# A change to a kernel

A Trainium2 kernel in raw Bass. Each change is traced through the code before it is run; then its result is given, and at the end why.

## The inputs

The reference program's inputs, by name, type and shape:

~~~text
L0_attn_x: float32 [2, 2048, 256]
L0_attn_Wq: float32 [2, 128, 256]
L0_attn_Wk: float32 [128, 256]
L0_attn_Wv: float32 [128, 256]
L0_attn_Wo: float32 [256, 256]
L0_ffn_Wg: float32 [256, 8]
L0_ffn_bg: float32 [8]
L0_ffn_Wt: float32 [256, 1]
L0_ffn_bt: float32 [1]
L0_ffn_W1: float32 [8, 256, 1024]
L0_ffn_b1: float32 [8, 1024]
L0_ffn_W2: float32 [8, 1024, 256]
L0_ffn_b2: float32 [8, 256]
L0_c: float32 [2, 256]
L0_wmod: float32 [256, 1536]
~~~

## The kernel

This version passes the check below. Parts that the changes do not touch are left out, as marked.

~~~python
from contextlib import ExitStack
import concourse.bass as bass
from concourse import mybir
F32 = mybir.dt.float32
F32R = mybir.dt.float32r
ALU = mybir.AluOpType
ACT = mybir.ActivationFunctionType
AX_X = mybir.AxisListType.X
P = 128
B, T, D = 2, 2048, 256
HS, NH = 128, 2
E, FF = 8, 1024
KD = D // P
NT = T // P
TILES = B * NT
FT = FF // P
UNIT = 4
UTOK = UNIT * P
UNITS = TILES // UNIT
QKV = (NH + 2) * HS
ROT = (NH + 1) * HS
SCALE = float(HS) ** -0.5
EPS = 1e-5
# ... lines 24 to 29 stand in the diff
    return (t + 2) // 2
def blocks_of(t, g):
    return range(2 * g, min(2 * g + 2, t + 1))
def chunks_of(t):
    return t // 4 + 1
# ... lines 35 to 40 stand in the diff
    kinds["N"] = [("N", t, h) for t in range(NT) for h in range(NH)]
    for k in ("T", "PV"):
        kinds[k] = [(k, t, g) for t in range(NT) for g in range(groups_of(t))]
    return kinds
STAGES = stages_by_kind()
AT = {stage: n + 1 for stages in STAGES.values() for n, stage in enumerate(stages)}
TOTAL = {kind: len(stages) for kind, stages in STAGES.items()}
def parts_of(stage):
    kind, t, g = stage
    head, chunk = divmod(g, 4)
# ... lines 51 to 53 left out
        after = [("rotT", t, 0, "DVE")]
# ... lines 55 to 85 left out
    if kind == "rope":
        return [("POOL", 1900, [("qkv", t, 0, "ACT"), ("rope", t - 1, 0, "DVE")]),
                ("DVE", 540, [("rope", t, 0, "POOL"), ("rotT", t - 1, 0, "PE")])]
    if kind == "rotT":
# ... lines 90 to 95 stand in the diff
                ("POOL", 180, [("norm", t, 0, "DVE")]),
                ("ACT", 330, [("norm", t, 0, "POOL")])]
# ... lines 98 to 102 left out
    if kind == "normT":
        before = [("hT", t + 1, 0, "POOL"), ("h2", t - 4, 0, "POOL"), ("gate", t - 4, 0, "PE")]
# ... lines 105 to 110 left out
PATIENCE = {'E': 100, 'h2': -200, 'gate': -400, 'qkv': -200, 'normT': -100, 'hT': -300, 'rstd': -1600, 'PV': 300, 'norm': -400, 'rope': 100, 'O': -300, 'xn': 300}
PASS_ON = 150
def order_stages(patience):
# ... lines 114 to 124 left out
    while heads:
        best = None
        for (engine, kind), i in heads.items():
# ... lines 128 to 145 left out
        _, engine, kind, stage, start, length, bank = best
# ... lines 147 to 155 left out
ORDER, _ = order_stages(PATIENCE)
def turns(kinds, banks):
    bank, before, last = {}, {}, [None] * banks
    for n, stage in enumerate(stage for stage in ORDER["PE"] if stage[0] in kinds):
        bank[stage], before[stage] = n % banks, last[n % banks]
        last[n % banks] = stage
# ... lines 162 to 168 stand in the diff
    outer = ExitStack()
    with outer:
        def sem(name):
            return outer.enter_context(nc.semaphore(name))
        def psum(name, shape):
            return outer.enter_context(nc.psum_tensor(name, shape, F32))
        def keep(name, shape, dt=F32):
            return outer.enter_context(nc.sbuf_tensor(name, shape, dt))
        score_ps = psum("score_ps", [P, 4, 512])
        tr_ps = psum("tr_ps", [P, 2, 512])
        o_ps = psum("o_ps", [P, 512])
        m_ps = psum("m_ps", [P, 512])
        h2_hi = keep("h2_hi", [P, KD, TILES * P], F32R)
# ... lines 182 to 193 stand in the diff
        s_pre_a = sem("s_pre_a")
        s_pre_d = sem("s_pre_d")
        s_pre_p = sem("s_pre_p")
        s_batch = sem("s_batch")
        pe_S, pe_T, pe_PV = sem("pe_S"), sem("pe_T"), sem("pe_PV")
        pe_qkv, pe_rotT, pe_Y, pe_gate = sem("pe_qkv"), sem("pe_rotT"), sem("pe_Y"), sem("pe_gate")
# ... lines 200 to 202 left out
        act_rot, act_h2, act_ln, act_rstd = sem("act_rot"), sem("act_h2"), sem("act_ln"), sem("act_rstd")
        dve_M, dve_top, dve_N = sem("dve_M"), sem("dve_top"), sem("dve_N")
        dve_sum = sem("dve_sum")
        dve_T, dve_O, dve_rot = sem("dve_T"), sem("dve_O"), sem("dve_rot")
        dve_logits, act_hf = sem("dve_logits"), sem("act_hf")
        dve_recip, dve_y0, dve_x1 = sem("dve_recip"), sem("dve_y0"), sem("dve_x1")
# ... lines 209 to 222 stand in the diff
        g_done = sem("g_done")
        down_done, dve_first, dve_evict = sem("down_done"), sem("dve_first"), sem("dve_evict")
        act_evict, pool_first, pool_evict = sem("act_evict"), sem("pool_first"), sem("pool_evict")
        pool_scaled, pool_out = sem("pool_scaled"), sem("pool_out")
        l_x1 = [sem(f"l_x1_{i}") for i in range(2)]
        s_out = [sem(f"s_out{i}") for i in range(2)]
        def wait_alone(eng, *waits):
            waits = [(w, v if isinstance(v, int) else eng.to_reg(v)) for w, v in waits]
            eng.wait_ge(l_ident, 16)
            for w in waits:
                eng.wait_ge(*w)
        attention = ExitStack()
        with attention:
            def sb(name, shape, dt=F32):
# ... lines 237 to 249 stand in the diff
            wo_raw, wo_ga = sb("wo_raw", [P, NH, D]), sb("wo_ga", [P, NH, D])
# ... lines 251 to 257 stand in the diff
            mod_b = sb("mod_b", [P, 4, KD])
            x_sb = sb("x_sb", [P, XS, D])
# ... lines 260 to 270 left out
            var_eps, ln_v, rs0, rs1, rs2, rs3, rstd = (sb(n, [P, 2]) for n in (
                "var_eps", "ln_v", "rs0", "rs1", "rs2", "rs3", "rstd"))
# ... lines 273 to 279 stand in the diff
            @block.sync
            def _(sp):
                sp.dma_start(ident_sb[:], ident).then_inc(l_ident, 16)
                sp.dma_start(c_cols[:], c).then_inc(l_c, 16)
                sp.dma_start(wmod_raw, wmod.rearrange("(k p) n -> p k n", p=P)).then_inc(l_wmod, 16)
                sp.dma_start(wqkv_raw, wqkvT.rearrange("(k p) n -> p k n", p=P)).then_inc(l_wqkv, 16)
                sp.dma_start(wo_raw[:], woT.rearrange("(h p) n -> p h n", p=P)).then_inc(l_wo, 16)
# ... lines 287 to 304 stand in the diff
                return s_x[t % XS], b * (per * 16) + (t // XS + 1) * 16
            @block.tensor
            def _(pe):
                pe.wait_ge(l_wmod, 16)
# ... lines 309 to 334 left out
                with pe.Fori(0, B) as b:
                    pe.wait_ge(s_batch, b * 4 + 4)
                    for stage in ORDER["PE"]:
# ... lines 338 to 358 left out
                        elif kind == "T":
                            pe.wait_ge(*done(act_E, b, "E", t, 4 + g // 2))
                            t_bank_free(b, stage)
                            for j in blocks_of(t, g):
# ... lines 363 to 369 stand in the diff
                            pe.wait_ge(*done(dve_T, b, "T", t, g))
                            if g == 0:
                                if t > 0:
                                    pe.wait_ge(*done(dve_O, b, "O", t - 1))
                                if ok(t - 3):
                                    pe.wait_ge(*done(dve_logits, b, "gate", t - 3))
# ... lines 376 to 434 left out
            def _(act):
# ... lines 436 to 438 left out
                with act.Fori(0, B) as b:
                    for kind, t, g in ORDER["ACT"]:
                        if kind == "E":
                            h, chunk = g // 4, g % 4
                            act.wait_ge(*done(dve_N, b, "N", t, h))
                            if ok(t - 2):
                                act.wait_ge(*done(pe_T, b, "T", t - 2, groups_of(t - 2) - 1))
                            if ok(t - 4):
                                act.wait_ge(*done(dve_x1, b, "Y", t - 4))
# ... lines 448 to 454 stand in the diff
                        elif kind == "T":
                            n = len(blocks_of(t, g)) * NH * P
                            slot = AT["T", t, g] % 2
                            act.wait_ge(*done(pe_T, b, "T", t, g))
                            before = AT["T", t, g] - 2
# ... lines 460 to 494 left out
                        elif kind == "normT":
# ... lines 496 to 503 left out
                            for i, tile in enumerate((t + 2, t - 3)):
                                if ok(tile):
                                    for k in range(KD):
                                        c0 = (i * KD + k) * P
                                        last = nc.scalar.activation(
# ... lines 509 to 514 stand in the diff
                                                 ACT.Copy).then_inc(act_h2, 1)
                    batch_end(act, b)
            @block.vector
            def _(dve):
                made = [0]
                def step(ins):
                    made[0] += 1
                    ins.then_inc(s_pre_d, 1)
                    dve.wait_ge(s_pre_d, made[0])
# ... lines 524 to 543 left out
                step(nc.vector.scalar_tensor_tensor(ga_rows[:], gates_raw[:, :, 0:D], 1.0, gates_abs[:, :, 0:D],
                                                    ALU.subtract, ALU.mult))
# ... lines 546 to 551 stand in the diff
                                            ga_rows[:, bass.ds(b, 1), :].broadcast_to([P, NH, D]),
                                            ALU.mult).then_inc(s_batch, 1)
# ... lines 554 to 559 left out
                    for kind, t, g in ORDER["DVE"]:
                        if kind == "M":
                            h, chunk = g // 4, g % 4
                            dve.wait_ge(*done(pe_S, b, "S", t, g))
                            w = min(512, (t + 1) * P - chunk * 512)
                            nc.vector.reduce_max(top[:, h, chunk:chunk + 1], score_ps[:, chunk, 0:w],
                                                 axis=AX_X).then_inc(dve_M, 1)
# ... lines 567 to 573 left out
                        elif kind == "T":
# ... lines 575 to 577 left out
                            nc.vector.tensor_tensor(pT_lo[:, slot, 0:n], tr_ps[:, T_BANK[kind, t, g], 0:n],
                                                    pT_hi[:, slot, 0:n].bitcast(F32),
                                                    ALU.subtract).then_inc(dve_T, 1)
                        elif kind == "O":
                            dve.wait_ge(*done(act_O, b, "O", t))
                            nc.vector.tensor_tensor(o_lo[:], o_ps[:, 0:NH * P], o_hi[:].bitcast(F32),
# ... lines 584 to 591 stand in the diff
                            dve.wait_ge(*done(pool_cos, b, "rope", t))
# ... lines 593 to 595 left out
                            nc.vector.tensor_tensor(turned(rot, 0), turned(rot_c, 0), turned(rot_s, 1),
                                                    ALU.subtract).then_inc(dve_even, 1)
# ... lines 598 to 606 left out
                        elif kind == "Y":
                            if t > 0:
                                dve.wait_ge(*done(dve_x1, b, "Y", t - 1))
                            nc.vector.reduce_sum(sum_sb[:], sums[:, t % 4, :, 0:chunks_of(t)],
                                                 axis=AX_X).then_inc(dve_sum, 1)
# ... lines 612 to 652 left out
            def _(pool):
# ... lines 654 to 661 left out
                with pool.Fori(0, B) as b:
                    for kind, t, g in ORDER["POOL"]:
# ... lines 664 to 684 left out
                        elif kind == "rstd":
                            made = lambda n: done(pool_ln, b, "rstd", t, 0, 4, 4 - n)
# ... lines 687 to 696 left out
                        elif kind == "h2":
                            wait_alone(pool, done(act_h2, b, "h2", t))
                            tok = bass.ds(b * T + t * P, P)
                            nc.gpsimd.tensor_tensor(h2_lo[:, :, tok], hf[:, 1, :, :], h2_hi[:, :, tok].bitcast(F32),
                                                    ALU.subtract).then_inc(pool_h2, 1)
# ... lines 702 to 704 left out
        with mixture:
            def mx(name, shape, dt=F32, ctx=mixture):
# ... lines 707 to 834 stand in the diff
                "p (t d) -> p t d", t=UNIT) for i in range(2)]
# ... lines 836 to 847 left out
            AHEAD = 2
            def gate_of(e, t, j):
                return gates[:].rearrange("p t e -> p (t e)")[:, bass.ds(t * (UNIT * E) + (j * E + e), 1)]
            def wait_slot(eng, e, t, f):
                u = e * UNITS + t
                if f >= 4:
                    wait_alone(eng, (h_free, u * (FT - 1) + (f - 4) + 1 + 3))
                elif f == 3:
                    wait_alone(eng, (down_done, u * UNIT + 1))
                else:
                    wait_alone(eng, (h_free, u * (FT - 1) + f + 1))
# ... lines 859 to 870 stand in the diff
                            sp.wait_ge(pool_out, t)
                            sp.dma_start(of[:, (t - 1) * UNIT:t * UNIT, :],
                                         acc[:, (t - 1) * UNIT:t * UNIT, :]).then_inc(s_out[t % 2], 16)
                        if t < UNITS:
                            if t >= 2:
                                sp.wait_ge(pool_out, t - 1)
                            sp.dma_start(slabs[t % 2], x1_dram[:, t * UNIT:(t + 1) * UNIT, :]).then_inc(l_x1[t % 2], 16)
                    for s in s_out:
                        sp.wait_ge(s, UNITS // 2 * 16)
                @block.tensor
                def _(pe):
                    pe.sem_inc(h_free, 3)
                    pe.sem_inc(down_done, 1)
                    def up(e, par, t, f):
                        n = hidden(e, t, f)
                        pe.wait_ge(up_free, n + 1)
                        tok = bass.ds(t * UTOK, UTOK)
                        i = 0
                        for k in range(KD):
                            for w, h in ((w1_hi, h2_hi), (w1_hi, h2_lo), (w1_lo, h2_hi)):
                                last = nc.tensor.matmul(up_ps[f % 4], w[par][:, k, f * P:(f + 1) * P], h[:, k, tok],
                                                        start=(i == 0), stop=(i == 3 * KD - 1))
                                i += 1
                        last.then_inc(up_done, 1)
                    def down(e, par, t, f):
                        n = hidden(e, t, f)
                        pe.wait_ge(lo_done, n + 2 + 1)
                        for j in range(UNIT):
                            if f == 0:
                                u = e * UNITS + t
                                pe.wait_ge(*((dve_evict, 2 * u + j + 1) if j < 2 else (act_evict, 2 * u + j - 1)))
                            tok = slice(j * P, (j + 1) * P)
                            nc.tensor.matmul(down_ps[j], h_hi[:, f % 4, tok],
                                             w2_both[par][:, f, :, :].rearrange("p a d -> p (a d)"),
                                             start=(f == 0), stop=False)
                            last = nc.tensor.matmul(down_ps[j][:, 0:D], h_lo[:, f % 4, tok],
                                                    w2_both[par][:, f, 0, :], start=False, stop=(f == FT - 1))
                            if f == FT - 1:
                                last.then_inc(down_done, 1)
                        if f < FT - 1:
                            last.then_inc(h_free, 1)
                    def unit(e, par, t, following, last):
                        for f in range(FT):
                            if f + AHEAD < FT:
                                up(e, par, t, f + AHEAD)
                            elif following:
                                if following[1] != par and f + AHEAD == FT:
# ... lines 918 to 925 stand in the diff
                    act.sem_inc(up_free, 4)
                    act.sem_inc(act_evict, 2)
                    def gelu(e, par, t, f):
                        n = hidden(e, t, f)
                        wait_alone(act, (up_done, n + 1), (lo_done, n + 1))
                        bias = b1_cols[:, bass.ds(e * FT + f, 1)]
                        nc.scalar.activation(g_sb[:, f % 2, :], up_ps[f % 4], ACT.Gelu_apprx_tanh,
                                             bias=bias).then_inc(g_done, 1)
                        wait_slot(act, e, t, f)
                        nc.scalar.activation(h_hi[:, f % 4, :], up_ps[f % 4], ACT.Gelu_apprx_tanh,
                                             bias=bias).then_inc(up_free, 1)
                    def unit(e, par, t, following, last):
                        for f in range(AHEAD, FT):
                            gelu(e, par, t, f)
                        if following:
                            for f in range(AHEAD):
                                gelu(*following, f)
                        u = e * UNITS + t
                        for j in (2, 3):
# ... lines 945 to 950 stand in the diff
                @block.vector
                def _(dve):
                    dve.sem_inc(lo_done, 2)
                    dve.sem_inc(dve_evict, 2)
                    def low(e, par, t, f):
                        n = hidden(e, t, f)
                        dve.wait_ge(g_done, n + 1)
                        dve.wait_ge(up_free, n + 4 + 1)
# ... lines 959 to 973 stand in the diff
                            dve.wait_ge(dve_first, 2 * u + j + 1)
# ... lines 975 to 992 stand in the diff
                    def split(e, par, t):
# ... lines 994 to 1029 left out
def kernel(L0_attn_x, L0_attn_Wq, L0_attn_Wk, L0_attn_Wv, L0_attn_Wo, L0_ffn_Wg, L0_ffn_bg, L0_ffn_Wt, L0_ffn_bt,
# ... lines 1031 to 1036 left out
    heads = [A(L0_attn_Wq)[0][order], A(L0_attn_Wq)[1][order], A(L0_attn_Wk)[order], A(L0_attn_Wv)]
    theta = np.float32(10000.0) ** (np.float32(-2.0) * np.arange(0, HS, 2, dtype=np.float32) / np.float32(HS))
# ... lines 1039 to 1045 stand in the diff
        "woT": A(L0_attn_Wo).T,
        "wgt": np.concatenate([A(L0_ffn_Wg), A(L0_ffn_Wt)], axis=1),
# ... lines 1048 to 1053 left out
        "wmod": A(L0_wmod),
        "cos": np.cos(angles.astype(np.float64)).astype(np.float32),
# ... lines 1056 to 1062 stand in the diff
    args = [nc.dram_tensor(n, a.shape, mybir.dt.from_np(a.dtype), kind="ExternalInput").ap()
            for n, a in arrays.items()]
# ... lines 1065 to 1068 left out
~~~

## The check

Each version is built for the chip and then run in the instruction-level simulator with its race detector on. The run must end, and the outputs must be finite and agree with the reference within bounds. A version can fail by a data race, a semaphore race, a deadlock, NaN or inf, wrong values, a read of memory that it has not written, or a refusal by the build. The simulator fills memory that was never written with NaN and refuses most reads of bytes that still belong to an earlier tile.

## Change 1, to the kernel above

~~~diff
--- before.py
+++ after.py
@@ -24,6 +24,8 @@
 XS = 6
 NG = E + 1
 MAX_THRESHOLD = 0.125
+GT = NT // 2
+G1_STEPS, G2_STEPS = 2, 12
 def ok(t):
     return 0 <= t < NT
 def groups_of(t):
@@ -35,6 +37,7 @@
 def stages_by_kind():
     kinds = {k: [(k, t, 0) for t in range(NT)] for k in ("hT", "qkv", "rope", "rotT", "O", "Y", "gate", "h2")}
     kinds.update({k: [(k, s, 0) for s in range(-3, NT + 2)] for k in ("norm", "rstd", "xn")})
+    kinds.update({k: [(k, half, 0) for half in range(NT // GT)] for k in ("G1", "G2")})
     kinds["normT"] = [("normT", s, 0) for s in range(-2, NT + 3)]
     for k in ("S", "M", "E"):
         kinds[k] = [(k, t, 4 * h + c) for t in range(NT) for h in range(NH) for c in range(chunks_of(t))]
@@ -90,6 +93,11 @@
         return [("PE", 320, [("rope", t, 0, "DVE"), ("S", t - 2, 4 + chunks_of(t - 2) - 1, "PE")]),
                 ("ACT", 420, [("rotT", t, 0, "PE"), ("S", t - 2, 4 + chunks_of(t - 2) - 1, "PE")]),
                 ("DVE", 540, [("rotT", t, 0, "ACT")])]
+    if kind == "G1":
+        return [("DVE", 350, [("gate", t * GT + GT - 1, 0, "DVE"), ("G2", t - 1, 0, "DVE")]),
+                ("ACT", 560, [("G1", t, 0, "DVE")])]
+    if kind == "G2":
+        return [("DVE", 1700, [("G1", t, 0, "ACT")])]
     n = ok(t + 3) + ok(t - 2)
     if kind == "norm":
         return [("DVE", 410 * n + 200, [("xn", t - 1, 0, "DVE"), ("Y", t - 2, 0, "DVE")]),
@@ -162,7 +170,7 @@
     return bank, before
 T_BANK, T_BEFORE = turns(("T", "normT"), 2)
 _, M_BEFORE = turns(("qkv", "Y", "rotT"), 1)
-def adaln_block(nc, x, wqkvT, woT, wgt, bgt, w1, b1, w2, b2, c, wmod, cos, sin, ident, mask, lo_rows, out):
+def adaln_block(nc, x, wqkvT, woT, wgt, bgt, w1, b1, w2, b2, c, wmod, cos, sin, ident, mask, out):
     xf = x.rearrange("b (t p) d -> p (b t) d", p=P)
     of = out.rearrange("b (t p) d -> p (b t) d", p=P)
     x1_dram = nc.dram_tensor("x1_scratch", [P, TILES, D], F32).ap()
@@ -182,12 +190,13 @@
         h2_lo = keep("h2_lo", [P, KD, TILES * P], F32R)
         w1_raw = keep("w1_raw", [P, KD, FF])
         ident_sb = keep("ident_sb", [P, P])
-        logits = keep("logits", [P, TILES, NG])
         gates = keep("gates", [P, TILES, E])
         gb_rows = keep("gb_rows", [P, B, D])
         b1_cols = keep("b1_cols", [P, E * FT])
-        s_ld = [sem(f"s_ld{i}") for i in range(14)]
-        (l_ident, l_c, l_wmod, l_wqkv, l_wo, l_cos, l_sin, l_mask, l_wgt, l_bgt, l_b1, l_w1, l_b2, l_lor) = s_ld
+        probs_even = keep("probs_even", [P, NH, T])
+        w2_raw = probs_even[:, 0, :].rearrange("p (f d) -> p f d", f=FT)
+        s_ld = [sem(f"s_ld{i}") for i in range(13)]
+        (l_ident, l_c, l_wmod, l_wqkv, l_wo, l_cos, l_sin, l_mask, l_wgt, l_bgt, l_b1, l_w1, l_b2) = s_ld
         s_x = [sem(f"s_x{i}") for i in range(XS)]
         s_st = [sem(f"s_st{i}") for i in range(2)]
         s_pre_e = sem("s_pre_e")
@@ -209,14 +218,11 @@
         dve_stats, dve_norm = sem("dve_stats"), sem("dve_norm")
         pool_sin, dve_even = sem("pool_sin"), sem("dve_even")
         pool_cos, dve_odd = sem("pool_cos"), sem("dve_odd")
+        dve_G1, act_G1, dve_G2 = sem("dve_G1"), sem("act_G1"), sem("dve_G2")
         pool_hT, pool_V, pool_h2 = sem("pool_hT"), sem("pool_V"), sem("pool_h2")
         pool_var, pool_ln, dve_xn = sem("pool_var"), sem("pool_ln"), sem("dve_xn")
-        s_gate = sem("s_gate")
-        s_gexp = sem("s_gexp")
-        s_b2 = sem("s_b2")
-        s_wst, s_wtr, s_wtc, s_init, s_acc = (sem("s_wst"), sem("s_wtr"), sem("s_wtc"),
-                                              sem("s_init"), sem("s_acc"))
-        s_first1, s_first2 = sem("s_first1"), sem("s_first2")
+        first_w1, first_w2, acc_zero = sem("first_w1"), sem("first_w2"), sem("acc_zero")
+        dve_bias = sem("dve_bias")
         l_w2 = sem("l_w2")
         split_chain, w_split = sem("split_chain"), sem("w_split")
         up_done, up_free, lo_done, h_free = sem("up_done"), sem("up_free"), sem("lo_done"), sem("h_free")
@@ -237,13 +243,13 @@
                 return attention.enter_context(nc.sbuf_tensor(name, shape, dt))
             k_hi, k_lo = sb("k_hi", [P, T], F32R), sb("k_lo", [P, T], F32R)
             v_hi, v_lo = sb("v_hi", [P, NT, HS], F32R), sb("v_lo", [P, NT, HS], F32R)
-            probs = sb("probs", [P, 2, NH, T])
-            wmod_raw = probs[:, 0, :, :].rearrange("p h t -> p (h t)")[:, 0:KD * 6 * D].rearrange(
+            probs = [probs_even, sb("probs_odd", [P, NH, T])]
+            wmod_raw = probs[0][:].rearrange("p h t -> p (h t)")[:, 0:KD * 6 * D].rearrange(
                 "p (k n) -> p k n", k=KD)
-            wqkv_raw = probs[:, 1, 0, 0:KD * QKV].rearrange("p (k n) -> p k n", k=KD)
-            s_rows = probs[:, 1, 1, 0:KD * B * P].rearrange("p (k b n) -> p k b n", k=KD, b=B)
-            gates_raw = probs[:, 1, 1, 1024:2048].rearrange("p (b n) -> p b n", b=B)
-            gates_abs = probs[:, 1, 0, 1024:2048].rearrange("p (b n) -> p b n", b=B)
+            wqkv_raw = probs[1][:, 0, 0:KD * QKV].rearrange("p (k n) -> p k n", k=KD)
+            s_rows = probs[1][:, 1, 0:KD * B * P].rearrange("p (k b n) -> p k b n", k=KD, b=B)
+            gates_raw = probs[1][:, 1, 1024:2048].rearrange("p (b n) -> p b n", b=B)
+            gates_abs = probs[1][:, 0, 1024:2048].rearrange("p (b n) -> p b n", b=B)
             pT_hi, pT_lo = sb("pT_hi", [P, 2, 512], F32R), sb("pT_lo", [P, 2, 512], F32R)
             cos_sb, sin_sb = sb("cos_sb", [P, NT, HS // 2]), sb("sin_sb", [P, NT, HS // 2])
             wqkv_hi, wqkv_lo = sb("wqkv_hi", [P, KD, QKV], F32R), sb("wqkv_lo", [P, KD, QKV], F32R)
@@ -251,7 +257,9 @@
             wo_hi, wo_lo = sb("wo_hi", [P, NH, D], F32R), sb("wo_lo", [P, NH, D], F32R)
             ga_rows = sb("ga_rows", [P, B, D])
             mask_raw, mask_r, ident_r = sb("mask_raw", [P, P]), sb("mask_r", [P, P], F32R), sb("ident_r", [P, P], F32R)
-            wgt_sb = sb("wgt_sb", [P, KD, NG])
+            wgt_sb, bgt_sb, logits = sb("wgt_sb", [P, KD, NG]), sb("bgt_sb", [P, NG]), sb("logits", [P, NT, NG])
+            less_max, exps, weights = (sb(n, [P, GT, E]) for n in ("less_max", "exps", "weights"))
+            exp_z, row_a, row_b, thr_a, thr_b = (sb(n, [P, GT]) for n in ("exp_z", "row_a", "row_b", "thr_a", "thr_b"))
             c_cols = sb("c_cols", [P, KD, B])
             c_exp, c_sig, c_rec, s_cols = (sb(n, [P, KD, B]) for n in ("c_exp", "c_sig", "c_rec", "s_cols"))
             mod_cols = sb("mod_cols", [P, B, 4, KD])
@@ -273,7 +281,7 @@
             def done(sem_, b, kind, t, g=0, times=1, minus=0):
                 return (sem_, b * (TOTAL[kind] * times) + AT[kind, t, g] * times - minus)
             def batch_end(eng, b):
-                wait_alone(eng, (act_h2, b * NT + NT), (pool_h2, b * NT + NT), (dve_logits, b * NT + NT),
+                wait_alone(eng, (act_h2, b * NT + NT), (pool_h2, b * NT + NT), (dve_G2, b * (NT // GT * G2_STEPS) + NT // GT * G2_STEPS),
                            (s_st[0], b * (NT // 2 * 16) + NT // 2 * 16), (s_st[1], b * (NT // 2 * 16) + NT // 2 * 16))
             attention_block = ExitStack()
             block = attention_block.enter_context(nc.Block())
@@ -287,18 +295,22 @@
                 sp.dma_start(cos_sb[:], cos.rearrange("(t p) n -> p t n", p=P)).then_inc(l_cos, 16)
                 sp.dma_start(sin_sb[:], sin.rearrange("(t p) n -> p t n", p=P)).then_inc(l_sin, 16)
                 sp.dma_start(mask_raw[:], mask).then_inc(l_mask, 16)
+                sp.dma_start(bgt_sb[:], bgt.partition_broadcast(P)).then_inc(l_bgt, 16)
                 sp.dma_start(wgt_sb[:], wgt.rearrange("(k p) n -> p k n", p=P)).then_inc(l_wgt, 16)
                 sp.dma_start(b1_cols[:], b1).then_inc(l_b1, 16)
                 sp.dma_start(w1_raw[:], w1[0].rearrange("(k p) n -> p k n", p=P)).then_inc(l_w1, 16)
-                with sp.Fori(0, B) as b:
+                for b in range(B):
                     for t in range(NT + XS):
+                        if b == B - 1 and t == NT - 1 + XS:
+                            sp.wait_ge(*done(pe_T, b, "T", NT - 2, groups_of(NT - 2) - 1))
+                            sp.dma_start(w2_raw, w2[0].rearrange("(f p) n -> p f n", p=P)).then_inc(l_w2, 16)
                         if t >= XS:
                             sp.wait_ge(*done(dve_x1, b, "Y", t - XS))
-                            sp.dma_start(x1_dram[:, bass.ds(b * NT + (t - XS), 1), :],
+                            sp.dma_start(x1_dram[:, b * NT + t - XS:b * NT + t - XS + 1, :],
                                          x1_sb[:, (t - XS) % 2:(t - XS) % 2 + 1, :]).then_inc(s_st[t % 2], 16)
                         if t < NT:
                             sp.dma_start(x_sb[:, t % XS:t % XS + 1, :],
-                                         xf[:, bass.ds(b * NT + t, 1), :]).then_inc(s_x[t % XS], 16)
+                                         xf[:, b * NT + t:b * NT + t + 1, :]).then_inc(s_x[t % XS], 16)
                     batch_end(sp, b)
             def x_loaded(b, t):
                 per = len(range(t % XS, NT, XS))
@@ -363,7 +375,7 @@
                                 for h in range(NH):
                                     c0 = ((j % 2) * NH + h) * P
                                     last = nc.tensor.transpose(tr_ps[:, T_BANK[stage], c0:c0 + P],
-                                                               probs[:, t % 2, h, j * P:(j + 1) * P], ident_sb[:])
+                                                               probs[t % 2][:, h, j * P:(j + 1) * P], ident_sb[:])
                             last.then_inc(pe_T, 1)
                         elif kind == "PV":
                             slot = AT["T", t, g] % 2
@@ -448,7 +460,7 @@
                             if t == 0 and g == 0:
                                 act.wait_ge(s_batch, b * 4 + 4)
                             w = min(512, (t + 1) * P - chunk * 512)
-                            nc.scalar.activation(probs[:, t % 2, h, chunk * 512:chunk * 512 + w],
+                            nc.scalar.activation(probs[t % 2][:, h, chunk * 512:chunk * 512 + w],
                                                  score_ps[:, chunk, 0:w], ACT.Exp,
                                                  bias=neg[:, h:h + 1], scale=SCALE,
                                                  accum_out=sums[:, t % 4, h, chunk:chunk + 1]).then_inc(act_E, 1)
@@ -509,6 +521,11 @@
                                             hf[:, i, k, :], tr_ps[:, T_BANK[kind, t, g], c0:c0 + P], ACT.Identity,
                                             scale=mod_b[:, 2 * i, k:k + 1], bias=mod_b[:, 2 * i + 1, k:k + 1])
                             last.then_inc(act_hf, 1)
+                        elif kind == "G1":
+                            act.wait_ge(*done(dve_G1, b, "G1", t, 0, G1_STEPS))
+                            nc.scalar.activation(exps[:], less_max[:], ACT.Exp).then_inc(act_G1, 1)
+                            nc.scalar.activation(exp_z[:], logits[:, t * GT:(t + 1) * GT, E], ACT.Exp,
+                                                 scale=-1.0).then_inc(act_G1, 1)
                         elif kind == "h2":
                             wait_alone(act, done(act_hf, b, "normT", t + 3))
                             nc.scalar.activation(h2_hi[:, :, bass.ds(b * T + t * P, P)], hf[:, 1, :, :],
@@ -546,6 +563,8 @@
                 step(nc.vector.scalar_tensor_tensor(gb_rows[:], gates_raw[:, :, D:2 * D], 1.0,
                                                     gates_abs[:, :, D:2 * D], ALU.subtract, ALU.mult))
                 dve.wait_ge(l_wo, 16)
+                dve.wait_ge(l_bgt, 16)
+                wide = lambda a: a[:].unsqueeze(2).broadcast_to([P, GT, E])
                 with dve.Fori(0, B) as b:
                     nc.vector.tensor_copy(mod_b[:].unsqueeze(1), mod_cols[:, bass.ds(b, 1), :, :]).then_inc(s_batch, 1)
                     nc.vector.tensor_tensor(wo_ga[:], wo_raw[:],
@@ -584,8 +603,38 @@
                                                     ALU.subtract).then_inc(dve_O, 1)
                         elif kind == "gate":
                             dve.wait_ge(*done(pe_gate, b, "gate", t))
-                            nc.vector.tensor_copy(logits[:, bass.ds(b * NT + t, 1), :],
-                                                  o_ps[:, NH * P:NH * P + NG].unsqueeze(1)).then_inc(dve_logits, 1)
+                            nc.vector.tensor_tensor(logits[:, t, :], o_ps[:, NH * P:NH * P + NG], bgt_sb[:],
+                                                    ALU.add).then_inc(dve_logits, 1)
+                        elif kind == "G1":
+                            made = lambda n: dve.wait_ge(*done(dve_G1, b, "G1", t, 0, G1_STEPS, G1_STEPS - n))
+                            tiles = slice(t * GT, (t + 1) * GT)
+                            dve.wait_ge(*done(dve_logits, b, "gate", t * GT + GT - 1))
+                            if t > 0:
+                                dve.wait_ge(*done(dve_G2, b, "G2", t - 1, 0, G2_STEPS))
+                            nc.vector.reduce_max(row_a[:], logits[:, tiles, 0:E], axis=AX_X).then_inc(dve_G1, 1)
+                            made(1)
+                            nc.vector.tensor_tensor(less_max[:], logits[:, tiles, 0:E], wide(row_a),
+                                                    ALU.subtract).then_inc(dve_G1, 1)
+                        elif kind == "G2":
+                            def step(ins, n):
+                                ins.then_inc(dve_G2, 1)
+                                dve.wait_ge(*done(dve_G2, b, "G2", t, 0, G2_STEPS, G2_STEPS - n))
+                            dve.wait_ge(*done(act_G1, b, "G1", t, 0, 2))
+                            step(nc.vector.reduce_sum(row_a[:], exps[:], axis=AX_X), 1)
+                            step(nc.vector.reciprocal(row_b[:], row_a[:]), 2)
+                            step(nc.vector.tensor_tensor(less_max[:], exps[:], wide(row_b), ALU.mult), 3)
+                            step(nc.vector.tensor_scalar_add(thr_a[:], exp_z[:], 1.0), 4)
+                            step(nc.vector.reciprocal(thr_b[:], thr_a[:]), 5)
+                            step(nc.vector.tensor_scalar(thr_a[:], thr_b[:], MAX_THRESHOLD, None, ALU.mult), 6)
+                            step(nc.vector.tensor_tensor(exps[:], less_max[:], wide(thr_a), ALU.subtract), 7)
+                            step(nc.vector.scalar_tensor_tensor(weights[:], exps[:], 0.0, exps[:],
+                                                                ALU.is_ge, ALU.mult), 8)
+                            step(nc.vector.reduce_sum(row_a[:], weights[:], axis=AX_X), 9)
+                            step(nc.vector.scalar_tensor_tensor(row_b[:], row_a[:], 0.0, row_a[:],
+                                                                ALU.is_equal, ALU.add), 10)
+                            step(nc.vector.reciprocal(thr_b[:], row_b[:]), 11)
+                            nc.vector.tensor_tensor(gates[:, bass.ds(b * NT + t * GT, GT), :], weights[:],
+                                                    wide(thr_b), ALU.mult).then_inc(dve_G2, 1)
                         elif kind == "rope":
                             turned = lambda a, eo: a[:, 0:ROT].rearrange("p (h e i) -> p h e i", e=2,
                                                                          i=HS // 2)[:, :, eo, :]
@@ -707,128 +756,13 @@
                 return ctx.enter_context(nc.sbuf_tensor(name, shape, dt))
             w1_hi = [mx(f"w1_hi{i}", [P, KD, FF], F32R) for i in range(2)]
             w1_lo = [mx(f"w1_lo{i}", [P, KD, FF], F32R) for i in range(2)]
-            w2_raw = mx("w2_raw", [P, FT, D])
             acc = mx("acc", [P, TILES, D])
+            g_sb = probs_even[:, 1, 0:2 * UTOK].rearrange("p (n k) -> p n k", n=2)
+            y_sb = probs_even[:, 1, 2 * UTOK:2 * UTOK + 4 * D].rearrange("p (n k) -> p n k", n=2)
             h_hi, h_lo = mx("h_hi", [P, 4, UTOK], F32R), mx("h_lo", [P, 4, UTOK], F32R)
-            g_sb = mx("g_sb", [P, 2, UTOK])
-            y_sb = mx("y_sb", [P, 2, 2 * D])
             w2_both = [mx("w2_both0", [P, FT, 2, D], F32R)]
-            start = ExitStack()
-            with start:
-                b2_raw, b2_low = (mx(n, [P, UNIT * D], F32, start) for n in ("b2_raw", "b2_low"))
-                b2_all = mx("b2_all", [P, UNIT * D], F32R, start)
-                lo_cols = mx("lo_cols", [P, 2], F32, start)
-                bgt_sb = mx("bgt_sb", [P, NG], F32, start)
-                ge0, ge1 = mx("ge0", [P, TILES, E], F32, start), mx("ge1", [P, TILES, E], F32, start)
-                gt = [mx(f"gt{i}", [P, TILES], F32, start) for i in range(5)]
-                w_hi, w_lo = mx("w_hi", [P, TILES, E], F32R, start), mx("w_lo", [P, TILES, E], F32R, start)
-                w_stack = mx("w_stack", [P, UNIT, 4, E], F32, start)
-                w_T = mx("w_T", [P, P], F32R, start)
-                with nc.Block() as block:
-                    @block.sync
-                    def _(sp):
-                        sp.dma_start(w2_raw[:], w2[0].rearrange("(f p) n -> p f n", p=P)).then_inc(l_w2, 16)
-                        sp.dma_start(bgt_sb[:], bgt.partition_broadcast(P)).then_inc(l_bgt, 16)
-                        sp.dma_start(lo_cols[:], lo_rows).then_inc(l_lor, 16)
-                        sp.wait_ge(s_b2, 1)
-                        for j in range(UNIT):
-                            for r in range(3):
-                                p0 = j * 4 * E + r * E
-                                sp.dma_start(b2_raw[p0:p0 + E, j * D:(j + 1) * D], b2).then_inc(l_b2, 16)
-                        sp.wait_ge(s_first1, 2)
-                        sp.dma_start(w1_raw[:], w1[1].rearrange("(k p) n -> p k n", p=P)).then_inc(l_w1, 16)
-                        sp.wait_ge(s_first2, 2)
-                        sp.dma_start(w2_raw[:], w2[1].rearrange("(f p) n -> p f n", p=P)).then_inc(l_w2, 16)
-                        sp.wait_ge(l_w1, 32)
-                        sp.wait_ge(l_w2, 32)
-                    @block.gpsimd
-                    def _(pool):
-                        nc.gpsimd.memset(b2_raw[:], 0.0).then_inc(s_b2, 1)
-                        pool.wait_ge(l_w2, 16)
-                        nc.gpsimd.tensor_copy(w2_both[0][:, :, 0, :], w2_raw[:]).then_inc(s_first2, 1)
-                        pool.wait_ge(s_first2, 1)
-                        nc.gpsimd.tensor_tensor(w2_both[0][:, :, 1, :], w2_raw[:],
-                                                w2_both[0][:, :, 0, :].bitcast(F32),
-                                                ALU.subtract).then_inc(s_first2, 1)
-                    @block.scalar
-                    def _(act):
-                        act.wait_ge(l_w1, 16)
-                        nc.scalar.activation(w1_hi[0][:], w1_raw[:], ACT.Copy).then_inc(s_first1, 1)
-                        act.wait_ge(s_gate, 3)
-                        nc.scalar.activation(ge1[:], ge0[:], ACT.Exp).then_inc(s_gexp, 1)
-                        nc.scalar.activation(gt[1][:], logits[:, :, E], ACT.Exp, scale=-1.0).then_inc(s_gexp, 1)
-                        for q in range(UNITS):
-                            act.wait_ge(s_wtr, q + 1)
-                            if q:
-                                act.wait_ge(s_init, q)
-                            nc.scalar.activation(w_T[:], tr_ps[:, 0, 0:P], ACT.Copy).then_inc(s_wtc, 1)
-                    @block.vector
-                    def _(dve):
-                        made = [0]
-                        def step(ins):
-                            made[0] += 1
-                            ins.then_inc(s_gate, 1)
-                            dve.wait_ge(s_gate, made[0])
-                        wide = lambda a: a[:].unsqueeze(2).broadcast_to([P, TILES, E])
-                        dve.wait_ge(l_bgt, 16)
-                        step(nc.vector.tensor_tensor(logits[:], logits[:],
-                                                     bgt_sb[:].unsqueeze(1).broadcast_to([P, TILES, NG]), ALU.add))
-                        step(nc.vector.reduce_max(gt[0][:], logits[:, :, 0:E], axis=AX_X))
-                        step(nc.vector.tensor_tensor(ge0[:], logits[:, :, 0:E], wide(gt[0]), ALU.subtract))
-                        dve.wait_ge(s_gexp, 2)
-                        step(nc.vector.reduce_sum(gt[2][:], ge1[:], axis=AX_X))
-                        step(nc.vector.reciprocal(gt[3][:], gt[2][:]))
-                        step(nc.vector.tensor_tensor(ge0[:], ge1[:], wide(gt[3]), ALU.mult))
-                        step(nc.vector.tensor_scalar_add(gt[2][:], gt[1][:], 1.0))
-                        step(nc.vector.reciprocal(gt[3][:], gt[2][:]))
-                        step(nc.vector.tensor_scalar(gt[4][:], gt[3][:], MAX_THRESHOLD, None, ALU.mult))
-                        step(nc.vector.tensor_tensor(ge1[:], ge0[:], wide(gt[4]), ALU.subtract))
-                        step(nc.vector.scalar_tensor_tensor(ge0[:], ge1[:], 0.0, ge1[:], ALU.is_ge, ALU.mult))
-                        step(nc.vector.reduce_sum(gt[0][:], ge0[:], axis=AX_X))
-                        step(nc.vector.scalar_tensor_tensor(gt[2][:], gt[0][:], 0.0, gt[0][:], ALU.is_equal, ALU.add))
-                        step(nc.vector.reciprocal(gt[3][:], gt[2][:]))
-                        step(nc.vector.tensor_tensor(gates[:], ge0[:], wide(gt[3]), ALU.mult))
-                        step(nc.vector.tensor_copy(w_hi[:], gates[:]))
-                        step(nc.vector.tensor_tensor(w_lo[:], gates[:], w_hi[:].bitcast(F32), ALU.subtract))
-                        step(nc.vector.memset(w_stack[:], 0.0))
-                        dve.wait_ge(l_b2, 16 * 3 * UNIT)
-                        dve.wait_ge(l_lor, 16)
-                        step(nc.vector.tensor_copy(b2_all[:], b2_raw[:]))
-                        step(nc.vector.tensor_tensor(b2_low[:], b2_raw[:], b2_all[:].bitcast(F32), ALU.subtract))
-                        step(nc.vector.tensor_scalar(b2_low[:], b2_low[:], lo_cols[:, 0:1], None, ALU.mult))
-                        step(nc.vector.scalar_tensor_tensor(b2_all[:], b2_all[:].bitcast(F32), lo_cols[:, 1:2],
-                                                            b2_low[:], ALU.mult, ALU.add))
-                        for q in range(UNITS):
-                            if q:
-                                dve.wait_ge(s_wtr, q)
-                            four = slice(q * UNIT, (q + 1) * UNIT)
-                            nc.vector.tensor_copy(w_stack[:, :, 0, :], w_hi[:, four, :].bitcast(F32))
-                            nc.vector.tensor_copy(w_stack[:, :, 1, :], w_hi[:, four, :].bitcast(F32))
-                            nc.vector.tensor_copy(w_stack[:, :, 2, :],
-                                                  w_lo[:, four, :].bitcast(F32)).then_inc(s_wst, 1)
-                            dve.wait_ge(s_init, q + 1)
-                            nc.vector.tensor_copy(acc[:, four, :].rearrange("p (a t) d -> p a (t d)", a=2),
-                                                  score_ps[:, 0:2, :]).then_inc(s_acc, 1)
-                        dve.wait_ge(s_first1, 1)
-                        nc.vector.tensor_tensor(w1_lo[0][:], w1_raw[:], w1_hi[0][:].bitcast(F32),
-                                                ALU.subtract).then_inc(s_first1, 1)
-                    @block.tensor
-                    def _(pe):
-                        pe.wait_ge(s_gate, 22)
-                        for q in range(UNITS):
-                            pe.wait_ge(s_wst, q + 1)
-                            if q:
-                                pe.wait_ge(s_wtc, q)
-                            nc.tensor.transpose(tr_ps[:, 0, 0:P], w_stack[:].rearrange("p a b c -> p (a b c)"),
-                                                ident_sb[:]).then_inc(s_wtr, 1)
-                            pe.wait_ge(s_wtc, q + 1)
-                            if q:
-                                pe.wait_ge(s_acc, q)
-                            for i in range(2):
-                                last = nc.tensor.matmul(score_ps[:, i, :], w_T[:], b2_all[:, i * 512:(i + 1) * 512],
-                                                        start=True, stop=True)
-                            last.then_inc(s_init, 1)
             w2_both.append(mx("w2_both1", [P, FT, 2, D], F32R))
+            b2_rows = mx("b2_rows", [P, 2, D])
             up_ps = [score_ps[:, i, :] for i in range(4)]
             down_ps = [tr_ps[:, 0, :], tr_ps[:, 1, :], o_ps[:], m_ps[:]]
             slabs = [w1_raw[:].rearrange("p k n -> p (k n)")[:, i * UNIT * D:(i + 1) * UNIT * D].rearrange(
@@ -859,12 +793,23 @@
             with nc.Block() as block:
                 @block.sync
                 def _(sp):
-                    with sp.Fori(0, E - 2) as e:
-                        sp.wait_ge(w_split, (e + 1) * (2 * UNITS))
-                        sp.dma_start(w1_raw[:].unsqueeze(1), w1[bass.ds(e + 2, 1)].rearrange(
-                            "e (k p) n -> p e k n", p=P)).then_inc(l_w1, 16)
-                        sp.dma_start(w2_raw[:].unsqueeze(1), w2[bass.ds(e + 2, 1)].rearrange(
-                            "e (f p) n -> p e f n", p=P)).then_inc(l_w2, 16)
+                    for e in range(2):
+                        sp.dma_start(b2_rows[:, e:e + 1, :], b2[e:e + 1].partition_broadcast(P)).then_inc(l_b2, 16)
+                    sp.wait_ge(first_w1, 2)
+                    sp.dma_start(w1_raw[:], w1[1].rearrange("(k p) n -> p k n", p=P)).then_inc(l_w1, 16)
+                    sp.wait_ge(first_w2, 2)
+                    sp.dma_start(w2_raw, w2[1].rearrange("(f p) n -> p f n", p=P)).then_inc(l_w2, 16)
+                    with sp.Fori(0, E // 2 - 1) as pair:
+                        for par in range(2):
+                            e = pair * 2 + par
+                            sp.wait_ge(w_split, (e + 1) * (2 * UNITS))
+                            sp.dma_start(w1_raw[:].unsqueeze(1), w1[bass.ds(e + 2, 1)].rearrange(
+                                "e (k p) n -> p e k n", p=P)).then_inc(l_w1, 16)
+                            sp.dma_start(w2_raw.unsqueeze(1), w2[bass.ds(e + 2, 1)].rearrange(
+                                "e (f p) n -> p e f n", p=P)).then_inc(l_w2, 16)
+                            sp.wait_ge(dve_bias, (e + 1) * (UNITS * UNIT))
+                            sp.dma_start(b2_rows[:, par:par + 1, :],
+                                         b2[bass.ds(e + 2, 1)].partition_broadcast(P)).then_inc(l_b2, 16)
                     sp.wait_ge(w_split, (E - 1) * (2 * UNITS))
                     for t in range(UNITS + 1):
                         if t > 0:
@@ -918,8 +863,10 @@
                                     pe.wait_ge(w_split, (e + 1) * (2 * UNITS))
                                 up(*following, f + AHEAD - FT)
                             down(e, par, t, f)
+                    pe.wait_ge(first_w1, 2)
                     for f in range(AHEAD):
                         up(0, 0, 0, f)
+                    pe.wait_ge(first_w2, 2)
                     experts(pe, unit)
                 @block.scalar
                 def _(act):
@@ -945,6 +892,10 @@
                             wait_alone(act, (down_done, u * UNIT + j + 2), (pool_evict, 2 * u + j - 1))
                             nc.scalar.activation(y_sb[:, j - 2, :], down_ps[j], ACT.Copy,
                                                  scale=gate_of(e, t, j)).then_inc(act_evict, 1)
+                    act.wait_ge(l_w1, 16)
+                    nc.scalar.activation(w1_hi[0][:], w1_raw[:], ACT.Copy).then_inc(first_w1, 1)
+                    act.wait_ge(l_w2, 16)
+                    nc.scalar.activation(w2_both[0][:, :, 0, :], w2_raw, ACT.Copy).then_inc(first_w2, 1)
                     for f in range(AHEAD):
                         gelu(0, 0, 0, f)
                     experts(act, unit)
@@ -959,15 +910,19 @@
                         nc.vector.tensor_tensor(h_lo[:, f % 4, :], g_sb[:, f % 2, :], h_hi[:, f % 4, :].bitcast(F32),
                                                 ALU.subtract).then_inc(lo_done, 1)
                     def unit(e, par, t, following, last):
+                        u = e * UNITS + t
+                        tile = lambda j: acc[:, bass.ds(t * UNIT + j, 1), :]
+                        dve.wait_ge(l_b2, e * 16 + 16)
                         for f in range(AHEAD, FT):
                             low(e, par, t, f)
+                            j = f - AHEAD - 1
+                            if 0 <= j < UNIT:
+                                nc.vector.scalar_tensor_tensor(tile(j), b2_rows[:, par:par + 1, :], gate_of(e, t, j),
+                                                               tile(j), ALU.mult, ALU.add).then_inc(dve_bias, 1)
                         if following:
-                            for f in range(AHEAD):
-                                low(*following, f)
-                        u = e * UNITS + t
-                        tile = lambda j: acc[:, bass.ds(t * UNIT + j, 1), :]
+                            low(*following, 0)
                         for j in (0, 1):
-                            dve.wait_ge(down_done, u * UNIT + j + 2)
+                            wait_alone(dve, (dve_bias, u * UNIT + j + 1), (down_done, u * UNIT + j + 2))
                             nc.vector.scalar_tensor_tensor(tile(j), down_ps[j][:, 0:D].unsqueeze(1), gate_of(e, t, j),
                                                            tile(j), ALU.mult, ALU.add).then_inc(dve_first, 1)
                         for j in (0, 1):
@@ -975,18 +930,31 @@
                             nc.vector.scalar_tensor_tensor(tile(j), down_ps[j][:, D:2 * D].unsqueeze(1),
                                                            gate_of(e, t, j), tile(j),
                                                            ALU.mult, ALU.add).then_inc(dve_evict, 1)
+                        if following:
+                            low(*following, 1)
+                    dve.wait_ge(first_w1, 1)
+                    nc.vector.tensor_tensor(w1_lo[0][:], w1_raw[:], w1_hi[0][:].bitcast(F32),
+                                            ALU.subtract).then_inc(first_w1, 1)
+                    dve.wait_ge(first_w2, 1)
+                    nc.vector.tensor_tensor(w2_both[0][:, :, 1, :], w2_raw, w2_both[0][:, :, 0, :].bitcast(F32),
+                                            ALU.subtract).then_inc(first_w2, 1)
                     for f in range(AHEAD):
                         low(0, 0, 0, f)
+                    dve.wait_ge(acc_zero, 1)
                     experts(dve, unit)
                 @block.gpsimd
                 def _(pool):
                     pool.sem_inc(pool_evict, 2)
+                    nc.gpsimd.memset(acc[:], 0.0).then_inc(acc_zero, 1)
                     def add(e, t):
                         u = e * UNITS + t
                         tile = lambda j: acc[:, bass.ds(t * UNIT + j, 1), :]
                         for n, sem_, before in ((0, pool_first, act_evict), (1, pool_evict, pool_first)):
                             for j in (2, 3):
-                                wait_alone(pool, (before, 2 * u + j - 1 + (2 if n == 0 else 0)))
+                                if n == 0:
+                                    wait_alone(pool, (dve_bias, u * UNIT + j + 1), (before, 2 * u + j - 1 + 2))
+                                else:
+                                    wait_alone(pool, (before, 2 * u + j - 1))
                                 nc.gpsimd.tensor_tensor(tile(j), tile(j),
                                                         y_sb[:, j - 2:j - 1, n * D:(n + 1) * D],
                                                         ALU.add).then_inc(sem_, 1)
@@ -1039,7 +1007,6 @@
     angles = np.arange(T, dtype=np.float32)[:, None] * theta.astype(np.float32)[None, :]
     rows = np.arange(P)
     mask = np.where(rows[None, :] > rows[:, None], np.float32(-2.0 ** 127), np.float32(0))
-    low = (rows % (4 * E) // E == 1).astype(np.float32)
     arrays = {
         "x": A(L0_attn_x),
         "wqkvT": np.concatenate(heads, axis=0).T,
@@ -1056,7 +1023,6 @@
         "sin": np.sin(angles.astype(np.float64)).astype(np.float32),
         "ident": np.eye(P, dtype=np.float32),
         "mask": mask.astype(np.float32),
-        "lo_rows": np.stack([low, 1 - low], axis=1),
     }
     arrays = {f"{n}_dram": np.ascontiguousarray(a) for n, a in arrays.items()}
     nc = bacc.Bacc("TRN2", target_bir_lowering=False, num_devices=1)
~~~

### Trace

1. Hunks in order.
- New constants `GT = 8`, `G1_STEPS = 2`, `G2_STEPS = 12`. New stage kinds G1 and G2 (two halves per batch) on DVE and ACT.
- `lo_rows` goes. `logits` moves into the attention pool as `[P, NT, NG]`. `probs_even` moves to the outer pool, with `w2_raw` as a view of its head 0.
- Semaphores: ten of the old start block and `l_lor` go. `dve_G1`, `act_G1`, `dve_G2`, `first_w1`, `first_w2`, `acc_zero` and `dve_bias` come.
- `probs` becomes a list of two. Small gating tiles are added. `batch_end` waits on `dve_G2`.
- Sync's batch loop is unrolled, with an early load of `w2[0]`.
- ACT and DVE gain G1 and G2, and the gate adds the bias.
- Mixture: the start block is removed. `g_sb` and `y_sb` are views of `probs_even` head 1, and `b2_rows [P, 2, D]` is new.
- The main block gains first-expert splits, b2 loads, DVE bias additions, an `acc` memset, and a changed order of `low`.

2. Space in the mixture. Outer: h2 65536, w1_raw 8192, ident 512, gates 1024, gb_rows 2048, b1_cols 256, probs_even 16384, which is 93952. Then w1 hi and lo 32768, acc 32768, h_hi and h_lo 16384, w2_both 32768, b2_rows 2048. The sum is 210688 bytes. The Trainium skill's SBUF page gives about 208 KiB usable, so about 2,100 bytes remain. Tensors on lines left out are not counted. Attention grows by 1540 − 1152 = 388 bytes. No refusal shows.

3. Does the early w2 load overwrite live probabilities? At `b == 1`, `t == 21`, sync waits `done(pe_T, b, "T", NT - 2, ...)`. Tile 14 is the last even tile, and its last transpose group has then read `probs[0]`. Tile 15 uses `probs[1]`. Closed by that wait.

4. G1 and G2 values. Half 0: DVE's max raises dve_G1 to 1, `made(1)` waits 1·2 − 1 = 1, and the subtract makes 2. ACT waits for 2 and raises act_G1 to 1, then 2. G2 waits for 2, steps 1 to 11 each wait on their own value, and the last write makes 12. Half 1 begins only after dve_G2 ≥ 12, so `row_a`, `exps` and `less_max` are free. `batch_end` needs 24 for batch 0. The same-engine reads after writes all have a wait. The bias operand `bgt_sb` is covered by `dve.wait_ge(l_bgt, 16)`. Rebinding `made` and `step` happens after the preamble's uses. This part holds.

5. First expert. ACT waits `l_w1` 16 and writes `w1_hi[0]`, making first_w1 1. DVE subtracts, making 2. PE waits for 2 before `up`, and sync waits for 2 before overwriting `w1_raw`. first_w2 works the same way before `down`. The second loads on `l_w1` and `l_w2` are therefore issued only after the first ones have been waited for. The counts there stay unambiguous.

6. Does DVE's new order lock up? PE at f=6 issues `up(following, 0)`, and at f=7 `up(following, 1)` and then `down` 7. ACT's gelu of following 0 needs lo_done of f=6, and following 1 needs f=7. Both are done in DVE's main loop. DVE then does `low(*following, 0)` and waits for down_done of f=7, which needs lo of f=7 only. ACT's evictions do not wait for `low(*following, 1)`. No cycle.

7. `acc`. Pool's memset raises acc_zero, and DVE waits for it before `experts`. In a unit, f=3..6 gives j=0..3, so dve_bias gains 4 per unit, 32 per expert. Pool waits `u * UNIT + j + 1` before its add. The next bias to the same tile comes 8 units later, behind ACT's `pool_evict` waits, which DVE's `low` follows through `g_done`. Ordered.

8. b2 loads: can one wait be met by different increments? Sync begins:
`for e in range(2): sp.dma_start(b2_rows[:, e:e + 1, :], ...).then_inc(l_b2, 16)`.
Nothing stands between the two issues, so both transfers are in flight on one semaphore. DVE's first unit does `dve.wait_ge(l_b2, e * 16 + 16)`, which is `l_b2 ≥ 16` with e=0. The DMA page says that a completion is counted in parts by up to 16 engines, that completion is not in order for one issuing engine, and that two transfers in flight sharing a semaphore can satisfy a wait before the first has landed. The value 16 can come from transfer 1, or from parts of both, while row 0 is still missing. The bias operation at f=3 would read `b2_rows[:, 0:1, :]` unordered with transfer 0.

9. Does something else close step 8? The waits DVE makes before its first bias are on first_w1, first_w2, acc_zero, g_done and up_free. None follows a b2 transfer. Being on the same queue does not help, since the skill states no completion order there.

10. A middle trip of the same stream. For pair 0, par 0, sync waits `dve_bias` ≥ 32 and loads row 2; expert 1 waits for 32. For par 1, sync waits ≥ 64, which expert 1 reaches, then loads row 3. Expert 2 waits for 48, while transfers 2 and 3 may both be pending. The last pair repeats this: row 7 is issued after expert 5, and expert 6 waits for 112 with 6 and 7 both possible. The waits of experts 2 to 6 have the ambiguity, as expert 0's has. Expert 7 waits for 128, the full total.

11. Contrast within the file: `s_x` has one semaphore per slot, `l_x1` one per slab, and `l_w1` and `l_w2` are gated as in step 5. `l_b2` has neither protection; the old code waited only for the full total of its 12 loads.

12. Remaining places. `gates` is written in the attention block and read in the next one. The views `g_sb` and `y_sb` lie in head 1 at columns 0 to 1023 and 1024 to 2047, which do not overlap each other or `w2_raw`. The body of `split` is left out.

13. Weighing. The arithmetic, space and slot order hold in the printed lines. The one fault found is step 8, present from expert 0 on every run: two unordered increments of 16 can meet `l_b2 ≥ 16`. The stale row would be a consequence; the ambiguous wait itself is what a race detector would meet. The forecast is a semaphore race, with a data race on `b2_rows` as the nearer alternative.

Verdict before the run: it fails with a semaphore race (chance of passing: 14 in 100).

### Result

The version failed with a semaphore race.

~~~text
SemaphoreRace: DVE (I-11150) waits for semaphore $112 s_ld12 >= 16, which can be met by SP (I-6590) (incremented it to 16) and also by SP (I-6591) (incremented it to 32): on hardware the wait may pass after either.
~~~

## Trying a fix

Step 8 found this fault: `s_ld12` is `l_b2`, and the increments to 16 and 32 are the two opening loads. Step 10 shows the same ambiguity for experts 2 to 6. A repair must give each row of `b2_rows` its own count.

~~~diff
--- before.py
+++ after.py
@@ -196,6 +196,6 @@
         probs_even = keep("probs_even", [P, NH, T])
         w2_raw = probs_even[:, 0, :].rearrange("p (f d) -> p f d", f=FT)
-        s_ld = [sem(f"s_ld{i}") for i in range(13)]
-        (l_ident, l_c, l_wmod, l_wqkv, l_wo, l_cos, l_sin, l_mask, l_wgt, l_bgt, l_b1, l_w1, l_b2) = s_ld
+        s_ld = [sem(f"s_ld{i}") for i in range(14)]
+        (l_ident, l_c, l_wmod, l_wqkv, l_wo, l_cos, l_sin, l_mask, l_wgt, l_bgt, l_b1, l_w1, *l_b2) = s_ld
         s_x = [sem(f"s_x{i}") for i in range(XS)]
         s_st = [sem(f"s_st{i}") for i in range(2)]
@@ -795,5 +795,5 @@
                 def _(sp):
                     for e in range(2):
-                        sp.dma_start(b2_rows[:, e:e + 1, :], b2[e:e + 1].partition_broadcast(P)).then_inc(l_b2, 16)
+                        sp.dma_start(b2_rows[:, e:e + 1, :], b2[e:e + 1].partition_broadcast(P)).then_inc(l_b2[e], 16)
                     sp.wait_ge(first_w1, 2)
                     sp.dma_start(w1_raw[:], w1[1].rearrange("(k p) n -> p k n", p=P)).then_inc(l_w1, 16)
@@ -810,5 +810,5 @@
                             sp.wait_ge(dve_bias, (e + 1) * (UNITS * UNIT))
                             sp.dma_start(b2_rows[:, par:par + 1, :],
-                                         b2[bass.ds(e + 2, 1)].partition_broadcast(P)).then_inc(l_b2, 16)
+                                         b2[bass.ds(e + 2, 1)].partition_broadcast(P)).then_inc(l_b2[par], 16)
                     sp.wait_ge(w_split, (E - 1) * (2 * UNITS))
                     for t in range(UNITS + 1):
@@ -913,5 +913,5 @@
                         u = e * UNITS + t
                         tile = lambda j: acc[:, bass.ds(t * UNIT + j, 1), :]
-                        dve.wait_ge(l_b2, e * 16 + 16)
+                        dve.wait_ge(l_b2[par], e * 8 + (16 - 8 * par))
                         for f in range(AHEAD, FT):
                             low(e, par, t, f)
~~~

Each row now has one semaphore. Expert `e` waits for 16, 32, 48 or 64 on it, and the next load of that row follows `dve_bias` reaching `(e + 1) * 32`, hence every DVE wait for expert `e`. One semaphore is added where the change removed more than it brought, and no bytes. The count assumes that `experts`, left out, passes `par` as the parity of `e`. A second fault in left-out lines is the main risk; passing is likely. Chance of passing: 80 in 100.

The patched version passed the check.

The run confirms that separate counts for the two rows of `b2_rows` satisfy the check; the patched version was not run on a chip. It cures the fault and gives up neither the overlap of the loads nor any part of the change, at the cost of one more semaphore. The cause's "must give each row of `b2_rows` its own count" is too strong: a sync wait for each load before the next would also do. The parity that the left-out `experts` passes was assumed.

## Why change 1 failed

The rule comes from the race message and from the Trainium skill's DMA page: a count of 16 shows that a load has landed only when no other load in flight together with it can add to the same semaphore. A chip can be harmed, if row 0 is late when the bias operation reads it (not run). Before the change, `dve.wait_ge(l_b2, 16 * 3 * UNIT)` asked for the full total of its loads.

The trace in hindsight. The forecast was right. Steps 8 and 10 decided it, and step 8 holds.

Step 6 is false in "which needs lo of f=7 only". Before `down` 7, PE also runs `up` of the following unit, which waits `up_free`; for its second chunk that needs the gelu of f=5. Where the expert changes, PE also waits `w_split`, whose increments stand on left-out lines. Its no-cycle finding thus rested partly on unseen lines; the patched version's pass settles it for the simulator. Step 2's sum could not include tensors on left-out lines; the build of the patched version settles the doubt.

To carry over. When a change streams loads through a two-slot buffer, check whether a wait for less than the total can be met while another load on the same semaphore is in flight; the DMA page asks for one semaphore per in-flight slot.
